# A change to a kernel

A Trainium2 kernel in raw Bass. Each change is traced through the code before it is run; then its result is given, and at the end why.

## The inputs

The reference program's inputs, by name, type and shape:

~~~text
L0_attn_x: float32 [4, 2048, 512]
L0_attn_ln_g: float32 [512]
L0_attn_ln_b: float32 [512]
L0_attn_W_qkv: float32 [512, 1536]
L0_attn_b_qkv: float32 [1536]
L0_attn_W_gate: float32 [512, 512]
L0_attn_b_gate: float32 [512]
L0_attn_W_proj: float32 [512, 512]
L0_attn_b_proj: float32 [512]
L0_ffn_U1: float32 [512, 128]
L0_ffn_V1: float32 [128, 2048]
L0_ffn_b1: float32 [2048]
L0_ffn_U2: float32 [2048, 128]
L0_ffn_V2: float32 [128, 512]
L0_ffn_b2: float32 [512]
~~~

## The kernel

This version passes the check below. Parts that the changes do not touch are left out, as marked.

~~~python
import concourse.bass as bass
from concourse import mybir
from contextlib import ExitStack
F32 = mybir.dt.float32
F32R = mybir.dt.float32r
ALU = mybir.AluOpType
ACT = mybir.ActivationFunctionType
AX = mybir.AxisListType
P = 128
BATCHES = 4
SEQ = 2048
DM = 512
HEAD = 32
DFF = 2048
RANK = 128
KT = DM // P
HPG = P // HEAD
FT = DFF // P
PAIRS = FT // 2
CHUNKS = BATCHES * SEQ // P
POSITIONS = SEQ // P
GROUP = 2 * P
GROUPS = CHUNKS // 2
EPS = 1e-5
NH = DM // HEAD
class Chunk:
    def __init__(self, p, off):
        self.p, self.off = p, off
        self.slot = off % 4
        self.half = off % 2
        m = 4 * p + off if isinstance(p, int) else None
        self.exists = m is None or 0 <= m < CHUNKS
        self.first = m is not None and m < BATCHES
        self.row = (p + off // 4) * P
    def done(self, per=1, i=1):
        return self.p * (4 * per) + (per * self.off + i)
    def dmas(self):
        return self.p * 16 + 16 * (self.off // 4 + 1)
class Group:
    def __init__(self, p, off):
        self.p, self.off = p, off
        g = 2 * p + off if isinstance(p, int) else None
        self.exists = g is None or 0 <= g < GROUPS
    def done(self, per=1, i=1):
        return self.p * (2 * per) + (per * self.off + i)
    def chunk(self, a):
        return Chunk(self.p, 2 * self.off + a)
def wait(eng, sem, value):
    if isinstance(value, int) and value <= 0:
        return
    eng.wait_ge(sem, value)
def is_last(p):
    return isinstance(p, int) and p == POSITIONS
def steps(step):
    for p in range(POSITIONS + 1):
        for b in range(BATCHES):
            step(p, b)
def block_kernel(nc, x, ln_g, ln_b, w_qkv, b_qkv, w_gate, b_gate, w_proj, b_proj,
                 u1, v1, b1, u2, v2, b2, out, carry_dram):
    ctx = ExitStack()
    with ctx:
        def sb(name, shape, dt=F32):
            return ctx.enter_context(nc.sbuf_tensor(name, shape, dt))
        def sb_over(name, over, shape, dt):
            with nc.sbuf_tensor(name, shape, F32) as first:
                pass
            return first, sb(over, shape, dt)
        def sem(name):
            return ctx.enter_context(nc.semaphore(name))
# ... lines 70 to 75 left out
        GATE, KEY, QUERY, VALUE = range(4)
        bias = sb("bias", [P, 4, DM])
# ... lines 78 to 86 left out
        x1s = sb("x1s", [P, 4, DM])
        zs = sb("zs", [P, DM])
        gate = sb("gate", [P, DM])
        keys = sb("keys", [P, 2, DM])
        values = sb("values", [P, 2, DM])
        queries = sb("queries", [P, DM])
# ... lines 93 to 102 left out
        query_t, key_t = sb("query_t", [P, KT, P]), sb("key_t", [P, KT, P])
        ot_hi, ot_lo = sb("ot_hi", [P, KT, P], F32R), sb("ot_lo", [P, KT, P], F32R)
        state_bd = sb("state_bd", [P, 4, KT, P])
        probs = sb("probs", [P, HPG, KT * P])
# ... lines 107 to 109 left out
        h_hi = sb("h_hi", [P, 2, 2 * GROUP], F32R)
        h_full, h_lo = sb_over("h_full", "h_lo", [P, 2, 2 * GROUP], F32R)
        lnb_wide = probs[:, 0, :].rearrange("p (k n) -> p k n", k=KT)
        def bank(name):
            return ctx.enter_context(nc.psum_tensor(name, [P, DM], F32))
        ps_a = bank("ps_a")
        ps_b = bank("ps_b")
        ps_t = bank("ps_t")
        ps_c = bank("ps_c")
        ps_d = bank("ps_d")
        ps_h = [bank("ps_h0"), bank("ps_h1")]
        ps_q = bank("ps_q")
        ps_scores = [ps_c, ps_d, ps_t, ps_a]
        names = """vectors_turned cols_ready stage_hi stage_lo stage_bias consts_pool state_zero
            biases late_biases vectors wide bias_ready
            x_stats x_small z_ready xb_ready tz_done zt_hi_ready zt_ready
            gate_done gate_evac gate_sig gate_scale_ready
            key_done key_steps key_ready key_hi_ready key_lo_ready
            query_done query_steps value_done value_ready
            sums_done den_steps tk_done key_t_ready tq_done query_t_ready
            scores_done probs_ready state_done state_ready ot_done ot_hi_ready ot_ready
            y_done x1_steps x1_small z1_ready x1b_ready tx_done x1t_hi_ready x1t_ready
            p_done pt_hi_ready pt_ready h_done h_full_ready h_hi_ready h_lo_ready
            qacc_done qt_hi_ready qt_ready result_done result_ready carry_in""".split()
        s = {n: sem(n) for n in names}
        x_in = [sem(f"x_in{i}") for i in range(4)]
        stored = [sem(f"stored{i}") for i in range(4)]
        carry_out = [sem(f"carry_out{i}") for i in range(4)]
        stage_in = [sem(f"stage_in{i}") for i in range(6)]
        wq_v = w_qkv.rearrange("(k p) n -> k p n", p=P)
        wg_v = w_gate.rearrange("(k p) n -> k p n", p=P)
        tiles = [(wg_v[k, :, :], wx_hi[:, k, GATE, :], wx_lo[:, k, GATE, :], None, None) for k in range(KT)]
        for group, third in ((KEY, 1), (QUERY, 0), (VALUE, 2)):
            tiles += [(wq_v[k, :, third * DM:(third + 1) * DM], wx_hi[:, k, group, :],
                       wx_lo[:, k, group, :], k, group) for k in range(KT)]
        wp_v = w_proj.rearrange("(k p) n -> k p n", p=P)
        tiles += [(wp_v[k, :, :], wp_hi[:, k, :], wp_lo[:, k, :], None, None) for k in range(KT)]
        flat = "p k n -> p (k n)"
        tiles.append((u1.rearrange("(k p) n -> p k n", p=P), u1_hi[:, :, :].rearrange(flat),
                      u1_lo[:, :, :].rearrange(flat), None, None))
        for i in range(FT // 4):
            four = slice(4 * i, 4 * i + 4)
            tiles.append((v1[:, i * DM:(i + 1) * DM], v1_hi[:, four, :].rearrange(flat),
                          v1_lo[:, four, :].rearrange(flat), None, None))
        for i in range(FT // 4):
            four = slice(4 * i, 4 * i + 4)
            tiles.append((u2[i * DM:(i + 1) * DM, :].rearrange("(k p) n -> p k n", p=P),
                          u2_hi[:, four, :].rearrange(flat), u2_lo[:, four, :].rearrange(flat), None, None))
        tiles.append((v2, v2_hi[:, :], v2_lo[:, :], None, None))
        FIRST = 4 * KT
        early_tiles = range(FIRST, FIRST + 3)
        late_tiles = [range(FIRST + 3, FIRST + 9), range(FIRST + 9, FIRST + 12), range(FIRST + 12, len(tiles))]
        def stage(t):
            i = t % 6
            return x1s[:, i, :] if i < 4 else h_full[:, i - 4, :]
        with_bias = [t for t, tile in enumerate(tiles) if tile[4] is not None]
        bias_order = [KEY, QUERY, VALUE]
        bias_banks = [ps_c, ps_d, ps_h[0]]
        block = ctx.enter_context(nc.Block())
        @block.sync
        def _(sp):
            def load_x(c):
                if not c.exists:
                    return
                wait(sp, s["x1_steps"], Chunk(c.p, c.off - 4).done(3, 1))
                sp.dma_start(xs[:, c.slot, :], x[c.slot, bass.ds(c.row, P), :]).then_inc(x_in[c.slot], 16)
            def store(c):
                sp.wait_ge(s["result_ready"], c.done())
                sp.dma_start(out[c.slot, bass.ds(c.row, P), :], x1s[:, c.slot, :]).then_inc(stored[c.slot], 16)
            at = 0
            for v, k in ((b1, FT), (ln_g, KT), (ln_b, KT)):
                sp.dma_start(vector_rows[at:at + k, :], v.rearrange("(k p) -> k p", p=P))\
                    .then_inc(s["vectors"], 16)
                at += k
            def load_tiles(ts):
                for t in ts:
                    src, slot = tiles[t][0], stage(t)
                    if t >= 6:
                        sp.wait_ge(s["stage_lo"], t - 5)
                        used = sum(w <= t - 6 for w in with_bias)
                        if used:
                            sp.wait_ge(s["stage_bias"], used)
                    dst = slot if len(src.shape) == 2 else slot.rearrange("p (k n) -> p k n", k=src.shape[1])
                    sp.dma_start(dst, src).then_inc(stage_in[t % 6], 16)
            load_x(Chunk(0, 0))
            load_tiles(range(8))
            load_x(Chunk(0, 1))
            load_tiles(range(8, FIRST))
            load_x(Chunk(0, 2))
            load_tiles(range(FIRST, FIRST + 6))
            def step(p, b):
                if isinstance(p, int) and 4 * p + b < 2:
                    load_tiles((range(FIRST + 6, FIRST + 9), range(FIRST + 9, len(tiles)))[b])
                if b % 2:
                    g = Group(p, (b - 5) // 2)
                    for a in range(2):
                        if g.exists:
                            store(g.chunk(a))
                c = Chunk(p, b)
                if c.exists:
                    sp.wait_ge(s["den_steps"], c.done(6, 2))
                    sp.dma_start(carry_dram[c.slot:c.slot + 1, :], key_sums[P - 1:P, :])\
                        .then_inc(carry_out[c.slot], 16)
                after = Chunk(p, b + 1)
                if after.exists and not after.first:
                    sp.wait_ge(carry_out[c.slot], c.dmas())
                    sp.dma_start(key_sums[:, :], carry_dram[after.slot:after.slot + 1, :].broadcast_to([P, DM]))\
                        .then_inc(s["carry_in"], 16)
                load_x(Chunk(p, b + 3))
            steps(step)
            for i in range(4):
                sp.wait_ge(stored[i], 16 * POSITIONS)
                sp.wait_ge(carry_out[i], 16 * POSITIONS)
        @block.gpsimd
        def _(pool):
            E = nc.gpsimd
            E.memset(causal, 1.0).then_inc(s["consts_pool"], 1)
            E.memset(ident[:, :], 0.0).then_inc(s["consts_pool"], 1)
            E.memset(minus_half[:, :], -0.5).then_inc(s["consts_pool"], 1)
            E.memset(eps_col[:, :], EPS).then_inc(s["consts_pool"], 1)
            E.memset(probs[:, 0, :], 1.0).then_inc(s["consts_pool"], 1)
            pool.wait_ge(s["consts_pool"], 5)
            E.affine_select(out=causal_r[:, :], in_=causal, compare_op=ALU.is_ge, fill=0.0, base=0,
                            pattern=[[1, P]], channel_multiplier=-1).then_inc(s["consts_pool"], 1)
            E.affine_select(out=ident[:, :], in_=ident[:, :], compare_op=ALU.not_equal, fill=1.0, base=0,
                            pattern=[[-1, P]], channel_multiplier=1).then_inc(s["consts_pool"], 1)
            pool.wait_ge(s["cols_ready"], 1)
            for k in range(KT):
                E.tensor_scalar(lnb_wide[:, k, :], lnb_wide[:, k, :], lnb_cols[:, k:k + 1], 0.0,
                                ALU.mult, ALU.add).then_inc(s["wide"], 1)
            def tiny(out_, a, b, op, sem_):
                E.tensor_tensor(out_, a, b, op).then_inc(sem_, 1)
# ... lines 242 to 258 left out
            def add_bias(c):
                if c.exists:
                    pool.wait_ge(s["z_ready"], c.done())
                    E.tensor_tensor(xs[:, c.slot, :], xs[:, c.slot, :], bias_proj[:, :], ALU.add)\
                        .then_inc(s["xb_ready"], 1)
            pool.wait_ge(s["consts_pool"], 7)
            small_stats(Chunk(0, 0))
            small_stats(Chunk(0, 1))
            pool.wait_ge(s["late_biases"], 16 * 2)
            add_bias(Chunk(0, 0))
            def h_tail(g, i):
                pool.wait_ge(s["h_hi_ready"], g.done(PAIRS, i + 1))
                E.tensor_tensor(h_lo[:, i % 2, :], h_full[:, i % 2, :], h_hi[:, i % 2, :].bitcast(F32),
                                ALU.subtract).then_inc(s["h_lo_ready"], 1)
            def step(p, b):
                n, c, d = Chunk(p, b), Chunk(p, b - 1), Chunk(p, b - 2)
                ffn = Group(p, (b - 3) // 2) if b % 2 else Group(p, (b - 4) // 2)
                pairs = range(4) if b % 2 else range(4, 8)
                if d.exists:
                    pool.wait_ge(s["z1_ready"], d.done())
                    E.tensor_tensor(x1s[:, d.slot, :], x1s[:, d.slot, :], bias_out[:, :], ALU.add)\
                        .then_inc(s["x1b_ready"], 1)
                if ffn.exists and b % 2 == 0 and not is_last(p):
                    h_tail(ffn, pairs[0])
                if n.exists:
                    eps_wide = eps_col[:, :].broadcast_to([P, DM])
                    pool.wait_ge(s["key_steps"], n.done(3, 3))
                    E.tensor_tensor(keys[:, n.half, :], keys[:, n.half, :], eps_wide, ALU.add)\
                        .then_inc(s["key_ready"], 1)
                if ffn.exists and not is_last(p):
                    if b % 2:
                        h_tail(ffn, pairs[0])
                    h_tail(ffn, pairs[1])
                add_bias(Chunk(p, b + 1))
                if n.exists:
                    pool.wait_ge(s["key_hi_ready"], n.done())
                    E.tensor_tensor(key_lo[:, :], keys[:, n.half, :], key_hi[:, :].bitcast(F32),
                                    ALU.subtract).then_inc(s["key_lo_ready"], 1)
                if ffn.exists and not is_last(p):
                    h_tail(ffn, pairs[2])
                    h_tail(ffn, pairs[3])
                if c.exists:
                    pool.wait_ge(s["x1_steps"], c.done(3, 3))
                    wait(pool, s["z1_ready"], d.done())
                    tiny(small1[:, 0:1], moments1[:, 1:2], eps_col[:, :], ALU.add, s["x1_small"])
                    pool.wait_ge(s["x1_small"], c.done(2, 1))
                    tiny(small1[:, 1:2], small1[:, 0:1], minus_half[:, :], ALU.pow, s["x1_small"])
                small_stats(Chunk(p, b + 2))
            steps(step)
        @block.scalar
        def _(act):
            E = nc.scalar
            act.dma_start(bias[:, GATE, :], b_gate.rearrange("(a n) -> a n", a=1).broadcast_to([P, DM]))\
                .then_inc(s["biases"], 16)
            act.wait_ge(s["vectors_turned"], 1)
            E.activation(cols[:, :], ps_q[:, 0:FT + 2 * KT], ACT.Copy).then_inc(s["cols_ready"], 1)
            act.wait_ge(s["cols_ready"], 1)
            def z_head(c):
                if c.exists:
                    act.wait_ge(s["tz_done"], c.done())
                    E.activation(zt_hi[:, :, :].rearrange(flat), ps_t[:, :], ACT.Copy)\
                        .then_inc(s["zt_hi_ready"], 1)
            def tile_heads(ts):
                for t in ts:
                    _, hi, _, k, _ = tiles[t]
                    act.wait_ge(stage_in[t % 6], 16 * (t // 6 + 1))
                    scale = 1.0 if k is None else g_cols[:, k:k + 1]
                    E.activation(hi, stage(t), ACT.Copy, scale=scale).then_inc(s["stage_hi"], 1)
            tile_heads(range(KT))
            z_head(Chunk(0, 0))
            tile_heads(range(KT, 6))
            b_row = b_qkv.rearrange("(a n) -> a n", a=1)
            for group, third in ((KEY, 1), (QUERY, 0), (VALUE, 2)):
                act.dma_start(bias[:, group, :], b_row[:, third * DM:(third + 1) * DM].broadcast_to([P, DM]))\
                    .then_inc(s["biases"], 16)
            tile_heads(range(6, FIRST))
            act.dma_start(bias_proj[:, :], b_proj.rearrange("(a n) -> a n", a=1).broadcast_to([P, DM]))\
                .then_inc(s["late_biases"], 16)
            act.dma_start(bias_out[:, :], b2.rearrange("(a n) -> a n", a=1).broadcast_to([P, DM]))\
                .then_inc(s["late_biases"], 16)
            def gelu(g, i):
                act.wait_ge(s["h_done"], g.done(PAIRS, i + 1))
                for a in range(2):
                    last = E.activation(h_full[:, i % 2, a * GROUP:(a + 1) * GROUP],
                                        ps_h[i % 2][:, a * GROUP:(a + 1) * GROUP], ACT.Gelu_apprx_tanh,
                                        bias=b1_cols[:, 2 * i + a:2 * i + a + 1])
                last.then_inc(s["h_full_ready"], 1)
            def step(p, b):
                n, c, d = Chunk(p, b), Chunk(p, b - 1), Chunk(p, b - 2)
                ffn = Group(p, (b - 3) // 2) if b % 2 else Group(p, (b - 4) // 2)
                pairs = range(4) if b % 2 else range(4, 8)
                if c.exists:
                    act.wait_ge(s["tq_done"], c.done())
                    E.activation(query_t[:, :, :].rearrange(flat), ps_t[:, :], ACT.Copy)\
                        .then_inc(s["query_t_ready"], 1)
                if n.exists:
                    act.wait_ge(s["gate_evac"], n.done())
                    E.activation(gate[:, :], gate[:, :], ACT.Sigmoid, accum_out=gate_sum[:, :])\
                        .then_inc(s["gate_sig"], 1)
                if isinstance(p, int) and 4 * p + b == 0:
                    tile_heads(early_tiles)
                if d.exists:
                    act.wait_ge(s["tx_done"], d.done())
                    E.activation(x1t_hi[:, :, d.half * P:(d.half + 1) * P],
                                 ps_t[:, :].rearrange("p (k n) -> p k n", k=KT), ACT.Copy)\
                        .then_inc(s["x1t_hi_ready"], 1)
                if c.exists:
                    act.wait_ge(s["tk_done"], c.done())
                    E.activation(key_t[:, :, :].rearrange(flat), ps_t[:, :], ACT.Copy)\
                        .then_inc(s["key_t_ready"], 1)
                if b % 2 and ffn.exists:
                    act.wait_ge(s["p_done"], ffn.done())
                    E.activation(pt_hi[:, :], ps_c[:, 0:GROUP], ACT.Copy).then_inc(s["pt_hi_ready"], 1)
                if ffn.exists and b % 2 == 0:
                    gelu(ffn, pairs[0])
                if ffn.exists and b % 2:
                    gelu(ffn, pairs[0])
                if ffn.exists:
                    gelu(ffn, pairs[1])
                if n.exists:
                    act.wait_ge(s["key_ready"], n.done())
                    E.activation(key_hi[:, :], keys[:, n.half, :], ACT.Copy).then_inc(s["key_hi_ready"], 1)
                if ffn.exists:
                    gelu(ffn, pairs[2])
                if c.exists:
                    act.wait_ge(s["ot_done"], c.done())
                    E.activation(ot_hi[:, :, :].rearrange(flat), ps_b[:, :], ACT.Copy)\
                        .then_inc(s["ot_hi_ready"], 1)
                z_head(Chunk(p, b + 1))
                if ffn.exists:
                    gelu(ffn, pairs[3])
                    if b % 2 == 0:
                        act.wait_ge(s["qacc_done"], ffn.done())
                        E.activation(qt_hi[:, :], ps_q[:, 0:GROUP], ACT.Copy).then_inc(s["qt_hi_ready"], 1)
                if isinstance(p, int) and 4 * p + b < 3:
                    tile_heads(late_tiles[b])
            steps(step)
        @block.vector
        def _(dve):
            E = nc.vector
            def x_stats_wait(c):
                if c.exists:
                    dve.wait_ge(x_in[c.slot], c.dmas())
                    wait(dve, s["x_small"], Chunk(c.p, c.off - 4).done(6, 6))
            def x_stats(c):
                if c.exists:
                    E.bn_stats(stats[:, c.slot, :], xs[:, c.slot, :]).then_inc(s["x_stats"], 1)
            def x_moments(c):
                if c.exists:
                    E.bn_aggr(moments[:, c.slot, :], stats[:, c.slot, :]).then_inc(s["x_stats"], 1)
            def x_norm(c):
                if c.exists:
                    dve.wait_ge(s["x_small"], c.done(6, 2))
                    before = Chunk(c.p, c.off - 3)
                    if before.exists:
                        dve.wait_ge(s["tx_done"], before.done())
                    E.tensor_scalar(zs[:, :], xs[:, c.slot, :], moments[:, c.slot, 0:1], small[:, c.slot, 1:2],
                                    ALU.subtract, ALU.mult).then_inc(s["z_ready"], 1)
            E.memset(state_bd[:, :, :, :].rearrange("p b k n -> p (b k n)"), 0.0).then_inc(s["state_zero"], 1)
            def first_stats(m):
                x_stats_wait(Chunk(0, m))
                x_stats(Chunk(0, m))
                dve.wait_ge(s["x_stats"], 2 * m + 1)
                x_moments(Chunk(0, m))
            first_stats(0)
            x_norm(Chunk(0, 0))
            dve.wait_ge(s["cols_ready"], 1)
            def z_tail(c):
                if c.exists:
                    dve.wait_ge(s["zt_hi_ready"], c.done())
                    E.tensor_tensor(zt_lo[:, :, :].rearrange(flat), ps_t[:, :],
                                    zt_hi[:, :, :].rearrange(flat).bitcast(F32), ALU.subtract)\
                        .then_inc(s["zt_ready"], 1)
            def tile_tails(ts):
                for t in ts:
                    _, hi, lo, k, _ = tiles[t]
                    dve.wait_ge(s["stage_hi"], t + 1)
                    if k is None:
                        E.tensor_tensor(lo, stage(t), hi.bitcast(F32), ALU.subtract)\
                            .then_inc(s["stage_lo"], 1)
                    else:
                        E.scalar_tensor_tensor(out=lo, in0=stage(t), scalar=g_cols[:, k:k + 1],
                                               in1=hi.bitcast(F32), op0=ALU.mult, op1=ALU.subtract)\
                            .then_inc(s["stage_lo"], 1)
            tile_tails(range(KT))
            z_tail(Chunk(0, 0))
            tile_tails(range(KT, 10))
            first_stats(1)
            tile_tails(range(10, FIRST))
            dve.wait_ge(s["biases"], 16 * 4)
            for i, group in enumerate(bias_order):
                dve.wait_ge(s["stage_bias"], KT * (i + 1))
                ps = bias_banks[i]
                E.tensor_tensor(bias[:, group, :], ps[:, :], bias[:, group, :], ALU.add)\
                    .then_inc(s["bias_ready"], 1)
            dve.wait_ge(s["bias_ready"], 3)
            def squared_relu(n, done, chain, ps, group, dst, between=lambda: None):
                dve.wait_ge(done, n.done())
                E.scalar_tensor_tensor(out=dst, in0=ps[:, :], scalar=small[:, n.slot, 4:5],
                                       in1=bias[:, group, :], op0=ALU.mult, op1=ALU.add).then_inc(chain, 1)
                dve.wait_ge(chain, n.done(3, 1))
                E.scalar_tensor_tensor(out=dst, in0=dst, scalar=gate_scale[:, 1:2], in1=gate[:, :],
                                       op0=ALU.mult, op1=ALU.mult).then_inc(chain, 1)
                between()
                dve.wait_ge(chain, n.done(3, 2))
                E.scalar_tensor_tensor(out=dst, in0=dst, scalar=0.0, in1=dst, op0=ALU.max, op1=ALU.mult)\
                    .then_inc(chain, 1)
            def h_head(g, i, tail=False):
                dve.wait_ge(s["h_full_ready"], g.done(PAIRS, i + 1))
                E.tensor_copy(h_hi[:, i % 2, :], h_full[:, i % 2, :]).then_inc(s["h_hi_ready"], 1)
                if tail:
                    dve.wait_ge(s["h_hi_ready"], g.done(PAIRS, i + 1))
                    dve.wait_ge(s["h_lo_ready"], g.done(PAIRS, i))
                    E.tensor_tensor(h_lo[:, i % 2, :], h_full[:, i % 2, :], h_hi[:, i % 2, :].bitcast(F32),
                                    ALU.subtract).then_inc(s["h_lo_ready"], 1)
            def step(p, b):
                n, c, d = Chunk(p, b), Chunk(p, b - 1), Chunk(p, b - 2)
                ffn = Group(p, (b - 3) // 2) if b % 2 else Group(p, (b - 4) // 2)
                pairs = range(4) if b % 2 else range(4, 8)
                finishing = is_last(p)
                def x1t_tail():
                    if d.exists:
                        dve.wait_ge(s["x1t_hi_ready"], d.done())
                        part = slice(d.half * P, (d.half + 1) * P)
                        E.tensor_tensor(x1t_lo[:, :, part], ps_t[:, :].rearrange("p (k n) -> p k n", k=KT),
                                        x1t_hi[:, :, part].bitcast(F32), ALU.subtract).then_inc(s["x1t_ready"], 1)
                if n.exists:
                    dve.wait_ge(s["gate_done"], n.done())
                    E.tensor_tensor(gate[:, :], ps_b[:, :], bias[:, GATE, :], ALU.add)\
                        .then_inc(s["gate_evac"], 1)
                    dve.wait_ge(s["gate_sig"], n.done())
                    E.tensor_scalar(gate_scale[:, 0:1], gate_sum[:, :], 1.0 / DM, EPS, ALU.mult, ALU.add)\
                        .then_inc(s["gate_scale_ready"], 1)
                    dve.wait_ge(s["gate_scale_ready"], n.done(2, 1))
                    E.reciprocal(gate_scale[:, 1:2], gate_scale[:, 0:1]).then_inc(s["gate_scale_ready"], 1)
                    dve.wait_ge(s["gate_scale_ready"], n.done(2, 2))
                    dve.wait_ge(s["x_small"], n.done(6, 6))
                    squared_relu(n, s["key_done"], s["key_steps"], ps_a, KEY, keys[:, n.half, :],
                                 x1t_tail)
                else:
                    x1t_tail()
                if b % 2:
                    g = Group(p, (b - 5) // 2)
                    for a in range(2):
                        if g.exists:
                            r = g.chunk(a)
                            ps = (ps_c, ps_d)[a]
                            dve.wait_ge(s["result_done"], g.done(2, a + 1))
                            dve.wait_ge(s["x1b_ready"], r.done())
                            E.tensor_tensor(x1s[:, r.slot, :], ps[:, :], x1s[:, r.slot, :], ALU.add)\
                                .then_inc(s["result_ready"], 1)
                if n.exists:
                    if c.exists:
                        dve.wait_ge(s["tq_done"], c.done())
                    squared_relu(n, s["query_done"], s["query_steps"], ps_b, QUERY, queries[:, :])
                x_norm(Chunk(p, b + 1))
                if b % 2 and ffn.exists:
                    dve.wait_ge(s["pt_hi_ready"], ffn.done())
                    E.tensor_tensor(pt_lo[:, :], ps_c[:, 0:GROUP], pt_hi[:, :].bitcast(F32), ALU.subtract)\
                        .then_inc(s["pt_ready"], 1)
                if ffn.exists and b % 2 == 0:
                    h_head(ffn, pairs[0], finishing)
                if n.exists:
                    dve.wait_ge(s["value_done"], n.done())
                    E.scalar_tensor_tensor(out=values[:, n.half, :], in0=ps_a[:, :],
                                           scalar=small[:, n.slot, 4:5], in1=bias[:, VALUE, :],
                                           op0=ALU.mult, op1=ALU.add).then_inc(s["value_ready"], 1)
                if isinstance(p, int) and 4 * p + b == 0:
                    tile_tails(early_tiles)
                if ffn.exists:
                    if b % 2:
                        h_head(ffn, pairs[0], finishing)
                    h_head(ffn, pairs[1], finishing)
                if c.exists:
                    dve.wait_ge(s["scores_done"], c.done())
                    for j in range(HPG):
                        E.tensor_tensor(probs[:, j, :].rearrange("p (k t) -> p k t", k=KT),
                                        ps_scores[j][:, :].rearrange("p (k t) -> p k t", k=KT),
                                        causal.unsqueeze(1).broadcast_to([P, KT, P]), ALU.mult)\
# ... lines 538 to 556 left out
                if n.exists:
# ... lines 558 to 563 left out
                    else:
                        dve.wait_ge(s["carry_in"], Chunk(n.p, n.off - 4).done(16, 16))
                        E.tensor_tensor(key_sums[:, :], ps_b[:, :], key_sums[:, :], ALU.add).then_inc(den_steps, 1)
                    dve.wait_ge(den_steps, n.done(6, 1))
                    dve.wait_ge(s["query_steps"], n.done(3, 3))
                    E.scalar_tensor_tensor(out=gate[:, :], in0=queries[:, :], scalar=EPS, in1=key_sums[:, :],
                                           op0=ALU.add, op1=ALU.mult).then_inc(den_steps, 1)
                    dve.wait_ge(den_steps, n.done(6, 2))
                    E.tensor_reduce(den[:, 0, :], gate[:, :].rearrange("p (h d) -> p h d", d=HEAD), AX.X,
                                    ALU.add).then_inc(den_steps, 1)
                    dve.wait_ge(den_steps, n.done(6, 3))
                    E.tensor_scalar(den[:, 1, :], den[:, 0, :], EPS, None, ALU.add).then_inc(den_steps, 1)
                    dve.wait_ge(den_steps, n.done(6, 4))
                    E.reciprocal(den[:, 2, :], den[:, 1, :]).then_inc(den_steps, 1)
                    dve.wait_ge(den_steps, n.done(6, 5))
                    by_head = queries[:, :].rearrange("p (h d) -> p h d", d=HEAD)
                    E.scalar_tensor_tensor(out=by_head, in0=by_head, scalar=EPS,
                                           in1=den[:, 2, :].unsqueeze(2).broadcast_to([P, NH, HEAD]),
                                           op0=ALU.add, op1=ALU.mult).then_inc(den_steps, 1)
                if c.exists:
                    dve.wait_ge(s["y_done"], c.done())
                    dve.wait_ge(s["xb_ready"], c.done())
                    before = Chunk(c.p, c.off - 4)
                    if before.exists:
                        dve.wait_ge(stored[c.slot], before.dmas())
                    E.tensor_tensor(x1s[:, c.slot, :], ps_a[:, :], xs[:, c.slot, :], ALU.add)\
                        .then_inc(s["x1_steps"], 1)
                    dve.wait_ge(s["x1_steps"], c.done(3, 1))
                    E.bn_stats(stats1[:, :], x1s[:, c.slot, :]).then_inc(s["x1_steps"], 1)
                    dve.wait_ge(s["x1_steps"], c.done(3, 2))
                    wait(dve, s["x1_small"], d.done(2, 2))
# ... lines 595 to 619 left out
        def _(pe):
            E = nc.tensor
            def product(ps, weights, moving, start=True, stop=True):
                last = len(weights) - 1
                for i, ((wh, wl), (mh, ml)) in enumerate(zip(weights, moving)):
                    E.matmul(ps, wh, mh, start=start and i == 0, stop=False)
                    E.matmul(ps, wh, ml, start=False, stop=False)
                    mm = E.matmul(ps, wl, mh, start=False, stop=stop and i == last)
                return mm
            def transpose4(src, done):
                for k in range(KT):
                    mm = E.transpose(ps_t[:, k * P:(k + 1) * P], src[:, k * P:(k + 1) * P], ident[:, :])
                mm.then_inc(done, 1)
            def project(group, ps, done):
                product(ps[:, :], [(zt_hi[:, k, :], zt_lo[:, k, :]) for k in range(KT)],
                        [(wx_hi[:, k, group, :], wx_lo[:, k, group, :]) for k in range(KT)]).then_inc(done, 1)
            pe.wait_ge(s["vectors"], 48)
            pe.wait_ge(s["consts_pool"], 7)
            rows = FT + 2 * KT
            E.transpose(ps_q[:, 0:rows], vector_rows, ident[0:rows, 0:rows]).then_inc(s["vectors_turned"], 1)
            def bias_products(i):
                if i == 0:
                    pe.wait_ge(s["wide"], KT)
                for t in with_bias[KT * i:KT * (i + 1)]:
                    k = tiles[t][3]
                    pe.wait_ge(stage_in[t % 6], 16 * (t // 6 + 1))
                    E.matmul(bias_banks[i][:, :], lnb_wide[:, k, :], stage(t), start=k == 0, stop=k == KT - 1)\
                        .then_inc(s["stage_bias"], 1)
            def tz(c):
                if not c.exists:
                    return
                pe.wait_ge(s["z_ready"], c.done())
                before = Chunk(c.p, c.off - 2)
                if before.exists:
                    pe.wait_ge(s["probs_ready"], before.done(HPG, HPG))
                transpose4(zs, s["tz_done"])
            tz(Chunk(0, 0))
            bias_products(0)
            def h_pair(g, i):
                if i == 0:
                    pe.wait_ge(s["pt_ready"], g.done())
                if i >= 2:
                    pe.wait_ge(s["h_full_ready"], g.done(PAIRS, i - 1))
                else:
                    wait(pe, s["h_full_ready"], Group(g.p, g.off - 1).done(PAIRS, PAIRS - 1 + i))
                for a in range(2):
                    j = 2 * i + a
                    mm = product(ps_h[i % 2][:, a * GROUP:(a + 1) * GROUP], [(v1_hi[:, j, :], v1_lo[:, j, :])],
                                 [(pt_hi[:, :], pt_lo[:, :])])
                mm.then_inc(s["h_done"], 1)
            def q_pair(g, i):
                pe.wait_ge(s["h_lo_ready"], g.done(PAIRS, i + 1))
                if i == 0:
                    wait(pe, s["qt_ready"], Group(g.p, g.off - 1).done())
                cols = [slice(a * GROUP, (a + 1) * GROUP) for a in range(2)]
                mm = product(ps_q[:, 0:GROUP], [(u2_hi[:, 2 * i + a, :], u2_lo[:, 2 * i + a, :]) for a in range(2)],
                             [(h_hi[:, i % 2, q], h_lo[:, i % 2, q]) for q in cols],
                             start=i == 0, stop=i == PAIRS - 1)
                if i == PAIRS - 1:
                    mm.then_inc(s["qacc_done"], 1)
            def step(p, b):
                n, c, d = Chunk(p, b), Chunk(p, b - 1), Chunk(p, b - 2)
                ffn = Group(p, (b - 3) // 2) if b % 2 else Group(p, (b - 4) // 2)
                result = Group(p, (b - 5) // 2) if b % 2 else None
                pairs = range(4) if b % 2 else range(4, 8)
                if n.exists:
                    pe.wait_ge(s["zt_ready"], n.done())
                    if c.exists:
                        pe.wait_ge(s["den_steps"], c.done(6, 1))
                    else:
                        bias_products(1)
                        pe.wait_ge(s["stage_lo"], KT)
                    project(GATE, ps_b, s["gate_done"])
                    if not c.exists:
                        bias_products(2)
                        pe.wait_ge(s["stage_lo"], 2 * KT)
                if c.exists:
                    pe.wait_ge(s["den_steps"], c.done(6, 6))
                    if n.exists:
                        pe.wait_ge(s["zt_ready"], n.done())
                    else:
                        pe.wait_ge(s["probs_ready"], d.done(HPG, HPG))
                    transpose4(queries, s["tq_done"])
                if n.exists:
                    if d.exists:
                        pe.wait_ge(s["x1_steps"], d.done(3, 1))
                    project(KEY, ps_a, s["key_done"])
                    if not c.exists:
                        pe.wait_ge(s["stage_lo"], FIRST)
                if d.exists:
                    pe.wait_ge(s["z1_ready"], d.done())
                    if c.exists:
                        pe.wait_ge(s["query_t_ready"], c.done())
                    else:
                        pe.wait_ge(s["probs_ready"], d.done(HPG, HPG))
                    transpose4(zs, s["tx_done"])
                if result is not None and result.exists:
                    pe.wait_ge(s["qt_ready"], result.done())
                    for a in range(2):
                        cols = slice(a * P, (a + 1) * P)
                        ps = (ps_c, ps_d)[a]
                        before = d if d.exists else Chunk(0, CHUNKS - 1)
                        if a:
                            pe.wait_ge(s["probs_ready"], before.done(HPG, 2))
                        else:
                            pe.wait_ge(s["state_ready"], before.done())
                        product(ps[:, :], [(qt_hi[:, cols], qt_lo[:, cols])], [(v2_hi[:, :], v2_lo[:, :])])\
                            .then_inc(s["result_done"], 1)
# ... lines 728 to 730 left out
                if c.exists:
# ... lines 732 to 735 left out
                    pe.wait_ge(s["key_ready"], c.done())
                    transpose4(keys[:, c.half, :], s["tk_done"])
                if b % 2 and ffn.exists:
                    if isinstance(p, int) and p == 0:
                        pe.wait_ge(s["stage_lo"], len(tiles))
                    pe.wait_ge(s["x1t_ready"], d.done())
                    pe.wait_ge(s["state_ready"], d.done())
                    if result.exists:
                        pe.wait_ge(s["result_ready"], result.chunk(0).done())
                    product(ps_c[:, 0:GROUP], [(u1_hi[:, k, :], u1_lo[:, k, :]) for k in range(KT)],
                            [(x1t_hi[:, k, :], x1t_lo[:, k, :]) for k in range(KT)]).then_inc(s["p_done"], 1)
                if ffn.exists and b % 2 == 0:
                    h_pair(ffn, pairs[0])
                if n.exists:
                    pe.wait_ge(s["key_steps"], n.done(3, 1))
                    project(VALUE, ps_a, s["value_done"])
                if ffn.exists and b % 2:
                    h_pair(ffn, pairs[0])
                if ffn.exists:
                    h_pair(ffn, pairs[1])
                if c.exists:
                    if n.exists:
                        pe.wait_ge(s["query_steps"], n.done(3, 1))
                    else:
                        pe.wait_ge(s["den_steps"], c.done(6, 1))
                    if not c.first:
                        pe.wait_ge(s["state_ready"], Chunk(c.p, c.off - 4).done())
                    if not c.first:
# ... lines 764 to 771 left out
                    if d.exists:
                        pe.wait_ge(s["state_ready"], d.done())
                        pe.wait_ge(s["probs_ready"], d.done(HPG, HPG))
                    if n.exists:
                        pe.wait_ge(s["value_ready"], n.done())
# ... lines 777 to 788 left out
                if c.exists:
                    pe.wait_ge(s["value_ready"], c.done())
                    pe.wait_ge(s["probs_ready"], c.done(HPG, 1))
                    for ft in range(KT):
                        cols = slice(ft * P, (ft + 1) * P)
# ... lines 794 to 798 left out
                if c.exists:
                    pe.wait_ge(s["probs_ready"], c.done(HPG, HPG))
                    for ft in range(KT):
                        for j in range(HPG):
# ... lines 803 to 820 left out
                if c.exists:
                    if c.first:
                        pe.wait_ge(s["stage_lo"], FIRST + KT)
                    pe.wait_ge(s["ot_ready"], c.done())
                    if n.exists:
# ... lines 826 to 833 left out
_INS = ['L0_attn_x', 'L0_attn_ln_g', 'L0_attn_ln_b', 'L0_attn_W_qkv', 'L0_attn_b_qkv', 'L0_attn_W_gate',
        'L0_attn_b_gate', 'L0_attn_W_proj', 'L0_attn_b_proj', 'L0_ffn_U1', 'L0_ffn_V1', 'L0_ffn_b1',
        'L0_ffn_U2', 'L0_ffn_V2', 'L0_ffn_b2']
def kernel(**inputs):
# ... lines 838 to 843 left out
    for name in _INS:
        a = _np.ascontiguousarray(inputs[name])
        arrays[name] = a
        args.append(nc.dram_tensor(name, a.shape, _mybir.dt.from_np(a.dtype), kind="ExternalInput").ap())
    out = nc.dram_tensor("out", (BATCHES, SEQ, DM), _mybir.dt.float32, kind="ExternalOutput").ap()
    carry_dram = nc.dram_tensor("carry_rows", (BATCHES, DM), _mybir.dt.float32, kind="Internal").ap()
# ... lines 850 to 853 left out
~~~

## The check

Each version is built for the chip and then run in the instruction-level simulator with its race detector on. The run must end, and the outputs must be finite and agree with the reference within bounds. A version can fail by a data race, a semaphore race, a deadlock, NaN or inf, wrong values, a read of memory that it has not written, or a refusal by the build. The simulator fills memory that was never written with NaN and refuses most reads of bytes that still belong to an earlier tile.

## Change 1, to the kernel above

~~~diff
--- before.py
+++ after.py
@@ -120,7 +120,7 @@
         ps_h = [bank("ps_h0"), bank("ps_h1")]
         ps_q = bank("ps_q")
         ps_scores = [ps_c, ps_d, ps_t, ps_a]
-        names = """vectors_turned cols_ready stage_hi stage_lo stage_bias consts_pool state_zero
+        names = """gate_bias vectors_turned cols_ready stage_hi stage_lo stage_bias consts_pool state_zero
             biases late_biases vectors wide bias_ready
             x_stats x_small z_ready xb_ready tz_done zt_hi_ready zt_ready
             gate_done gate_evac gate_sig gate_scale_ready
@@ -135,7 +135,7 @@
         x_in = [sem(f"x_in{i}") for i in range(4)]
         stored = [sem(f"stored{i}") for i in range(4)]
         carry_out = [sem(f"carry_out{i}") for i in range(4)]
-        stage_in = [sem(f"stage_in{i}") for i in range(6)]
+        stage_in = [sem(f"stage_in{i}") for i in range(4 * KT)]
         wq_v = w_qkv.rearrange("(k p) n -> k p n", p=P)
         wg_v = w_gate.rearrange("(k p) n -> k p n", p=P)
         tiles = [(wg_v[k, :, :], wx_hi[:, k, GATE, :], wx_lo[:, k, GATE, :], None, None) for k in range(KT)]
@@ -159,9 +159,17 @@
         FIRST = 4 * KT
         early_tiles = range(FIRST, FIRST + 3)
         late_tiles = [range(FIRST + 3, FIRST + 9), range(FIRST + 9, FIRST + 12), range(FIRST + 12, len(tiles))]
+        RING = 6
+        stages = [x1s[:, i, :] for i in range(4)] + [h_full[:, i, :] for i in range(2)]
+        stages += [keys[:, i, :] for i in range(2)] + [queries[:, :]]
+        stages += [probs[:, i, :] for i in range(1, HPG)] + [values[:, i, :] for i in range(2)]
+        stages += [t_[:, :, :].rearrange(flat) for t_ in (query_t, key_t)]
+        def stage_of(t):
+            return t if t < FIRST else (t - FIRST) % RING
         def stage(t):
-            i = t % 6
-            return x1s[:, i, :] if i < 4 else h_full[:, i - 4, :]
+            return stages[stage_of(t)]
+        def tile_landed(eng, t):
+            eng.wait_ge(stage_in[stage_of(t)], 16 if t < FIRST else 16 * ((t - FIRST) // RING + 2))
         with_bias = [t for t, tile in enumerate(tiles) if tile[4] is not None]
         bias_order = [KEY, QUERY, VALUE]
         bias_banks = [ps_c, ps_d, ps_h[0]]
@@ -184,17 +192,18 @@
             def load_tiles(ts):
                 for t in ts:
                     src, slot = tiles[t][0], stage(t)
-                    if t >= 6:
-                        sp.wait_ge(s["stage_lo"], t - 5)
-                        used = sum(w <= t - 6 for w in with_bias)
+                    if t >= FIRST:
+                        before = max(t - FIRST if t < FIRST + RING else t - RING, 0)
+                        sp.wait_ge(s["stage_lo"], before + 1)
+                        used = sum(w <= before for w in with_bias)
                         if used:
                             sp.wait_ge(s["stage_bias"], used)
                     dst = slot if len(src.shape) == 2 else slot.rearrange("p (k n) -> p k n", k=src.shape[1])
-                    sp.dma_start(dst, src).then_inc(stage_in[t % 6], 16)
+                    sp.dma_start(dst, src).then_inc(stage_in[stage_of(t)], 16)
             load_x(Chunk(0, 0))
-            load_tiles(range(8))
+            load_tiles(range(2 * KT))
             load_x(Chunk(0, 1))
-            load_tiles(range(8, FIRST))
+            load_tiles(range(2 * KT, FIRST))
             load_x(Chunk(0, 2))
             load_tiles(range(FIRST, FIRST + 6))
             def step(p, b):
@@ -309,7 +318,7 @@
         def _(act):
             E = nc.scalar
             act.dma_start(bias[:, GATE, :], b_gate.rearrange("(a n) -> a n", a=1).broadcast_to([P, DM]))\
-                .then_inc(s["biases"], 16)
+                .then_inc(s["gate_bias"], 16)
             act.wait_ge(s["vectors_turned"], 1)
             E.activation(cols[:, :], ps_q[:, 0:FT + 2 * KT], ACT.Copy).then_inc(s["cols_ready"], 1)
             act.wait_ge(s["cols_ready"], 1)
@@ -321,17 +330,17 @@
             def tile_heads(ts):
                 for t in ts:
                     _, hi, _, k, _ = tiles[t]
-                    act.wait_ge(stage_in[t % 6], 16 * (t // 6 + 1))
+                    tile_landed(act, t)
                     scale = 1.0 if k is None else g_cols[:, k:k + 1]
                     E.activation(hi, stage(t), ACT.Copy, scale=scale).then_inc(s["stage_hi"], 1)
             tile_heads(range(KT))
             z_head(Chunk(0, 0))
-            tile_heads(range(KT, 6))
+            tile_heads(range(KT, 2 * KT))
             b_row = b_qkv.rearrange("(a n) -> a n", a=1)
             for group, third in ((KEY, 1), (QUERY, 0), (VALUE, 2)):
                 act.dma_start(bias[:, group, :], b_row[:, third * DM:(third + 1) * DM].broadcast_to([P, DM]))\
                     .then_inc(s["biases"], 16)
-            tile_heads(range(6, FIRST))
+            tile_heads(range(2 * KT, FIRST))
             act.dma_start(bias_proj[:, :], b_proj.rearrange("(a n) -> a n", a=1).broadcast_to([P, DM]))\
                 .then_inc(s["late_biases"], 16)
             act.dma_start(bias_out[:, :], b2.rearrange("(a n) -> a n", a=1).broadcast_to([P, DM]))\
@@ -445,13 +454,12 @@
             tile_tails(range(KT, 10))
             first_stats(1)
             tile_tails(range(10, FIRST))
-            dve.wait_ge(s["biases"], 16 * 4)
-            for i, group in enumerate(bias_order):
+            def add_rows(i):
+                dve.wait_ge(s["biases"], 16 * 3)
                 dve.wait_ge(s["stage_bias"], KT * (i + 1))
-                ps = bias_banks[i]
-                E.tensor_tensor(bias[:, group, :], ps[:, :], bias[:, group, :], ALU.add)\
-                    .then_inc(s["bias_ready"], 1)
-            dve.wait_ge(s["bias_ready"], 3)
+                mine = bias[:, bias_order[i], :]
+                E.tensor_tensor(mine, bias_banks[i][:, :], mine, ALU.add).then_inc(s["bias_ready"], 1)
+                dve.wait_ge(s["bias_ready"], i + 1)
             def squared_relu(n, done, chain, ps, group, dst, between=lambda: None):
                 dve.wait_ge(done, n.done())
                 E.scalar_tensor_tensor(out=dst, in0=ps[:, :], scalar=small[:, n.slot, 4:5],
@@ -484,6 +492,8 @@
                                         x1t_hi[:, :, part].bitcast(F32), ALU.subtract).then_inc(s["x1t_ready"], 1)
                 if n.exists:
                     dve.wait_ge(s["gate_done"], n.done())
+                    if not c.exists:
+                        dve.wait_ge(s["gate_bias"], 16)
                     E.tensor_tensor(gate[:, :], ps_b[:, :], bias[:, GATE, :], ALU.add)\
                         .then_inc(s["gate_evac"], 1)
                     dve.wait_ge(s["gate_sig"], n.done())
@@ -493,6 +503,8 @@
                     E.reciprocal(gate_scale[:, 1:2], gate_scale[:, 0:1]).then_inc(s["gate_scale_ready"], 1)
                     dve.wait_ge(s["gate_scale_ready"], n.done(2, 2))
                     dve.wait_ge(s["x_small"], n.done(6, 6))
+                    if not c.exists:
+                        add_rows(0)
                     squared_relu(n, s["key_done"], s["key_steps"], ps_a, KEY, keys[:, n.half, :],
                                  x1t_tail)
                 else:
@@ -510,6 +522,8 @@
                 if n.exists:
                     if c.exists:
                         dve.wait_ge(s["tq_done"], c.done())
+                    else:
+                        add_rows(1)
                     squared_relu(n, s["query_done"], s["query_steps"], ps_b, QUERY, queries[:, :])
                 x_norm(Chunk(p, b + 1))
                 if b % 2 and ffn.exists:
@@ -519,6 +533,8 @@
                 if ffn.exists and b % 2 == 0:
                     h_head(ffn, pairs[0], finishing)
                 if n.exists:
+                    if not c.exists:
+                        add_rows(2)
                     dve.wait_ge(s["value_done"], n.done())
                     E.scalar_tensor_tensor(out=values[:, n.half, :], in0=ps_a[:, :],
                                            scalar=small[:, n.slot, 4:5], in1=bias[:, VALUE, :],
@@ -642,7 +658,7 @@
                     pe.wait_ge(s["wide"], KT)
                 for t in with_bias[KT * i:KT * (i + 1)]:
                     k = tiles[t][3]
-                    pe.wait_ge(stage_in[t % 6], 16 * (t // 6 + 1))
+                    tile_landed(pe, t)
                     E.matmul(bias_banks[i][:, :], lnb_wide[:, k, :], stage(t), start=k == 0, stop=k == KT - 1)\
                         .then_inc(s["stage_bias"], 1)
             def tz(c):
@@ -654,7 +670,6 @@
                     pe.wait_ge(s["probs_ready"], before.done(HPG, HPG))
                 transpose4(zs, s["tz_done"])
             tz(Chunk(0, 0))
-            bias_products(0)
             def h_pair(g, i):
                 if i == 0:
                     pe.wait_ge(s["pt_ready"], g.done())
@@ -687,11 +702,10 @@
                     if c.exists:
                         pe.wait_ge(s["den_steps"], c.done(6, 1))
                     else:
-                        bias_products(1)
                         pe.wait_ge(s["stage_lo"], KT)
                     project(GATE, ps_b, s["gate_done"])
                     if not c.exists:
-                        bias_products(2)
+                        bias_products(0)
                         pe.wait_ge(s["stage_lo"], 2 * KT)
                 if c.exists:
                     pe.wait_ge(s["den_steps"], c.done(6, 6))
@@ -705,7 +719,8 @@
                         pe.wait_ge(s["x1_steps"], d.done(3, 1))
                     project(KEY, ps_a, s["key_done"])
                     if not c.exists:
-                        pe.wait_ge(s["stage_lo"], FIRST)
+                        bias_products(1)
+                        pe.wait_ge(s["stage_lo"], 3 * KT)
                 if d.exists:
                     pe.wait_ge(s["z1_ready"], d.done())
                     if c.exists:
@@ -747,6 +762,9 @@
                 if ffn.exists and b % 2 == 0:
                     h_pair(ffn, pairs[0])
                 if n.exists:
+                    if not c.exists:
+                        bias_products(2)
+                        pe.wait_ge(s["stage_lo"], FIRST)
                     pe.wait_ge(s["key_steps"], n.done(3, 1))
                     project(VALUE, ps_a, s["value_done"])
                 if ffn.exists and b % 2:
~~~

### Trace

1. The hunks in order.
 - Names: adds semaphore `gate_bias`.
 - `stage_in`: 6 to 16 semaphores.
 - Staging map: `RING`, `stages`, `stage_of`, `tile_landed`. Tiles 0..15 get one buffer each (x1s 0-3, h_full 0-1, keys 0-1, queries, probs 1-3, values 0-1, query_t, key_t). Later tiles use `(t - FIRST) % 6`.
 - Sync: tiles below 16 load without waits, and the wait arithmetic for the rest is new.
 - Scalar: gate row on `gate_bias`, waits through `tile_landed`, heads regrouped at 8.
 - Vector: the `bias` loop becomes `add_rows(0..2)` in chunk 0's step, plus a `gate_bias` wait.
 - Tensor: `bias_products(0..2)` move after the GATE, KEY and before the VALUE products; `stage_lo` waits become 4, 8, 12, 16.

2. Tile count. GATE is 0-3, KEY 4-7, QUERY 8-11, VALUE 12-15, w_proj 16-19, u1 is 20, v1 is 21-24, u2 is 25-28, v2 is 29. So `len(tiles)` is 30. `stages` has 4+2+2+1+3+2+2 = 16 entries, matching `range(4 * KT)`. Each is [P, 512] F32, the shape of a staged tile.

3. Semaphore values. `stage_in[0]` gets 16 from tile 0, 32 from tile 16, 48 from 22, 64 from 28. `tile_landed` asks 16, then 16*((16-16)//6+2)=32, (22-16)//6+2=3 gives 48, and 28 gives 64. Could two loads on one semaphore be in flight together? Tile 16 has `before` = 0 and waits `stage_lo` >= 1. Tile 22 has `before` = 16 and waits >= 17. Each tail follows its head, which followed the full count. No mixed counts.

4. Do the ring loads respect the PE's reads? Tile 20 reuses h_full 0 (tile 4): `before` = 4, `stage_lo` >= 5, `used` = 1. Tile 21: >= 6, `used` = 2. Tile 22: `used` = 12. These cover the reads of the previous tile in each slot.

5. Do the borrowed buffers survive until chunk 0 or 1 writes them? keys 0 holds tile 6: `add_rows(0)` waits `stage_bias` >= 4 and `key_done` follows `stage_lo` >= 8, both before the write. queries holds tile 8: `add_rows(1)` needs 8, and the PE waits `stage_lo` >= 12 ahead of the place for the QUERY product (left out). values 0 holds tile 12: `add_rows(2)` needs 12, and VALUE follows `stage_lo` >= 16. query_t and key_t are written in step 1 after `tq_done`/`tk_done`, which the PE issues after all bias products. probs 1-3 are written in step 1 after `scores_done`. probs 0, the `lnb_wide` operand, is last read by `bias_products(2)`, and Vector has seen `stage_bias` 12. Aliases in the left-out declarations cannot be judged.

6. Bias banks. `bias_products(0)` writes ps_c and `add_rows(0)` reads it after `stage_bias` >= 4, then waits `bias_ready` >= 1. ps_d and ps_h[0] go the same way with 8 and 12. Accumulation starts at `k == 0` and each group has its own bank. Their next printed uses, in step 1 and later, come after Vector results issued beyond those waits. `biases` totals 3*16 = 48, matching `16 * 3`. The gate row is covered by `gate_bias` >= 16 before chunk 0's gate evacuation.

7. Deadlock at start? Scalar heads 0-3 need only loads. z_head(0) needs `tz_done`, from zs and the PE. Heads 4-15 need loads that sync issues without waiting. Vector tails 0-15 then finish, and the PE passes `stage_lo` 4, 8, 12, 16. Sync's tile 20 waits on `stage_bias` 1, which the PE gives after GATE. Tiles 22-24 need `stage_lo` 17-19, from the early tails 16-18 in Vector's step 0. None of these needs a later sync load. The chain is acyclic.

8. The ring also chooses which buffer the late tiles use. Who else uses those buffers at that time? The old map put 28 at 28 % 6 = 4 and 29 at 5, both h_full, which Gelu first writes in step 3. The new map gives 22 x1s 0, 23 x1s 1, 24 x1s 2, 25 x1s 3, 26 h_full 0, 27 h_full 1, 28 x1s 0, 29 x1s 1.

9. Tile 28 against chunk 0. Sync loads 28 in step 1 through `load_tiles(range(FIRST + 9, len(tiles)))`. `before` = 22, so it waits `stage_lo` >= 23 and `stage_bias` >= 12, then writes x1s 0. Its head is in `late_tiles[2]`, range(28, 30), run by Scalar at the end of step 2.
 Vector in step 1 has c = Chunk 0 and executes `E.tensor_tensor(x1s[:, c.slot, :], ps_a[:, :], xs[:, c.slot, :], ALU.add)` into x1s 0. Its printed waits are `y_done` >= 1 and `xb_ready` >= 1. `before.exists` is false for chunk 0, so even `stored` is not awaited.

10. Can another chain order the two? For the DMA first, something before Vector's write would have to show that tile 28 has landed, as `stage_in[0]` >= 64 does. The only printed observer of tile 28 is Scalar's head at the end of step 2, and `y_done` of chunk 0 comes from the PE in step 1, where the printed `stage_lo` demand is `FIRST + KT` = 20. For Vector first, the load would have to wait for something that follows that write, such as `x1_steps`. It waits only for 23 tails and the bias products, with the earlier step-0 wait on `den_steps` of chunk 0, itself before chunk 0's x1 write. Vector's late tails are left out, but tail 22 concerns the slot's former tile and does not observe tile 28's landing. The writes are unordered. The Trainium skill's DMA page makes the full completion increment the signal that data has landed, and Vector does not await it.

11. Values either way. If the DMA lands first, Vector overwrites u2's last quarter before Scalar splits it in step 2. If it lands later, it destroys chunk 0's x1, which `bn_stats`, the bias add and the residual in step 5 need. `h_full` offers no cover, as tile 28 no longer goes there. Tile 29 in x1s 1 similarly meets chunk 1's write in step 2.

12. Weighing. Startup order, counts and bias banks hold on the printed lines. The remap places tile 28 in live x1s 0, with the DMA write unordered against Vector's write and reads. The race detector should meet that before outputs are compared; wrong values would be the next symptom. The forecast is a data race.

Verdict before the run: it fails with a data race (chance of passing: 4 in 100).

### Result

The version failed with a data race.

~~~text
RaceCondition: Single-core race (core 0)
WRITE(x1s) without proper synchronization with prior op WRITE(x1s) that updates stage_in0 to 64, but this WRITE only waited on stage_in0 >= 48. The prior op is SDMA packets on HWDGE queue of SP (qSPDynamicHW) engines 0,1,2,3,4,5,6,7,8,9,10,11,12,13,14,15 (#36 on engine 0).
Prior Instruction I-111 :  SP DMACopy wait:S[stage_bias]>=12 out=[dt.float32@x1s_set:[[2048, 128], [128, 4], [1, 128]]] in=[dt.float32@L0_ffn_U2_set+196608:[[128, 128], [16384, 4], [1, 128]]] queue=qSPDynamicHW mode=Copy oob_is_err=True cce_op=AluOpType.bypass single_packet=False ant_dge_precooked=True  update:S[stage_in0]+=16
Current Instruction I-4823 : DVE TensorTensor wait:S[xb_ready]>=1 out=[dt.float32@x1s_set:[[2048, 128], [1, 512]]] in=[dt.float32@ps_a_set:[[512, 128], [1, 512]], dt.float32@xs_set:[[2048, 128], [1, 512]]] op=AluOpType.add  update:S[x1_steps]++1
~~~

## Trying a fix

Steps 8 to 10 found it. I-111 is tile 28's load, taking `stage_in0` to 64; I-4823, chunk 0's x1 write, waits only `xb_ready` >= 1, and its order reaches only 48. The repair must restore `t % RING`, putting tiles 28 and 29 in `h_full`, with matching `before`.

~~~diff
--- before.py
+++ after.py
@@ -166,5 +166,5 @@
         stages += [t_[:, :, :].rearrange(flat) for t_ in (query_t, key_t)]
         def stage_of(t):
-            return t if t < FIRST else (t - FIRST) % RING
+            return t if t < FIRST else t % RING
         def stage(t):
             return stages[stage_of(t)]
@@ -194,5 +194,5 @@
                     src, slot = tiles[t][0], stage(t)
                     if t >= FIRST:
-                        before = max(t - FIRST if t < FIRST + RING else t - RING, 0)
+                        before = stage_of(t) if t < FIRST + RING else t - RING
                         sp.wait_ge(s["stage_lo"], before + 1)
                         used = sum(w <= before for w in with_bias)
~~~

Tile 24 is the last in x1s 0 and is due in step 0; tiles 25 to 27 precede their slots' x1 writes, and 28 and 29 precede Gelu. Tiles 16 and 17 now follow tiles 4 and 5, so they wait `stage_bias` 1 and 2, which need no ring load. Landing counts stay 32, 48, 64. Borrowed start buffers and aliases in left-out lines remain a smaller risk, as the failed run had already reached step 1. Chance of passing: 90 in 100.

The patched version passed the check.

The pass bears out the remap as the fault, in the simulator; the patched version was not run on a chip. The patch cures it and keeps the sixteen start buffers. What it gives up: tile 16's load, and those queued behind it, now wait for `stage_lo` >= 5 and `stage_bias` >= 1, where tile 16 needed one tail. I-4823 itself carries only the `xb_ready` wait; on the same engine `dve.wait_ge(s["y_done"], c.done())` stands before it. That "the repair must restore `t % RING`" says too much: it is one repair, and another map or wait could also do, if it puts the late tiles' loads, heads and tails before the x1 writes, or keeps the loads off those buffers while x1 is still needed. That tiles 24 to 27 are split before their slots' x1 writes rests in part on Vector's late tails, which are left out. Neither hunk was run alone.

## Why change 1 failed

The rule that decides the case is from the Trainium skill's DMA page: data has landed only at the full completion increment. Before the change, `t % 6` kept the last two tiles in `h_full`, whose first `gelu` write follows `p_done`, and so `stage_lo` at `len(tiles)`. A chip is exposed too: a late load destroys chunk 0's x1, and an early one is overwritten before its head reads it (damage on a chip not run).

The trace in hindsight. The forecast was right. Steps 8 to 10 decided it, and the message names the same pair. Step 5 left aliases in the left-out declarations open, and step 10 met left-out late tails; the message's `stage_in0 >= 48` settles the latter. The later pass supports the startup order, counts and bias banks of steps 3 to 7 in the simulator, though its ring placement differs. Step 11's second clash, tile 29 in `x1s` slot 1 against chunk 1's write, was not run to a report; the patched version lacks it, since 29 % 6 = 5 is `h_full`.

To carry over. When a change renumbers a staging ring laid over working buffers, list which buffer each last tile now takes and when that buffer gets its real use. Waits on the slot's former tile do not protect the real use from the new load.
